# A change to a kernel

A Trainium2 kernel in raw Bass for eight cores. Each change is traced through the code before it is run; then its result is given, and at the end why.

## The inputs

From the reference program:

~~~python
kernel_name = 'mk_adj_preln_d1_adj_r2_3d3795'
_drawn_inputs = setup_inputs
def setup_inputs(seed: int=0):
    np.random.seed(seed)
    _w = jnp.asarray
    def _rec_inputs():
        import jax
        import jax.numpy as jnp
        _gk = jax.random.key(seed)
        x = -1.394e-06 + 0.9999 * jax.random.normal(jax.random.fold_in(_gk, 1), (8192, 256), jnp.float32)
        _a = jax.random.bernoulli(jax.random.fold_in(_gk, 2), 0.000488281, (8192, 8192))
        _a = jnp.logical_or(_a, jnp.swapaxes(_a, -1, -2))
        _a = jnp.logical_or(_a, jnp.eye(8192, dtype=bool))
        adj = _a.astype(jnp.int32)
        return (x, adj)
    x, adj = _rec_inputs()
    def _L0_gnn_setup():
        import jax, jax.numpy as jnp
        import numpy as np
        N = 4096
        IN_F = 256
        OUT_F = 256
        ALPHA = 0.2
        NEG_BIG = -9000000000000000.0
        key = jax.random.key(seed)
        k1, k2, k3, k4 = jax.random.split(key, 4)
        adjacency = jax.random.randint(k1, (N, N), 0, 2, dtype=jnp.int32)
        features = jax.random.normal(k2, (N, IN_F), dtype=jnp.float32)
        W = jax.random.normal(k3, (IN_F, OUT_F), dtype=jnp.float32) * (1.0 / np.sqrt(IN_F))
        attn = jax.random.normal(k4, (2 * OUT_F, 1), dtype=jnp.float32) * 0.05
        return {'adjacency': adjacency, 'features': features, 'W': W, 'attn': attn}
    _L0_gnn_all = _L0_gnn_setup()
    _L0_gnn_in = {k: v for k, v in _L0_gnn_all.items() if k in ('W', 'attn')}
    del _L0_gnn_all
    return {'x': x, 'adj': adj, 'L0_gnn_W': _L0_gnn_in['W'], 'L0_gnn_attn': _L0_gnn_in['attn']}
def setup_inputs(seed=0):
    import zlib
    import numpy as np
    out = dict(_drawn_inputs(seed))
    spreads = {}
    factors = {}
    for name, (base, spread) in spreads.items():
        noise = np.random.default_rng([zlib.crc32(name.encode()), seed]).standard_normal(out[name].shape)
        drawn = base * np.exp(spread * noise) if base else spread * noise
        out[name] = jnp.asarray(drawn.astype(out[name].dtype))
    for name, factor in factors.items():
        out[name] = (out[name] * factor).astype(out[name].dtype)
    return out
~~~

## The kernel

This version passes the check below. Parts that the changes do not touch are left out, as marked.

~~~python
import math
from contextlib import ExitStack
import numpy as np
import concourse.bass as bass
import concourse.mybir as mybir
FP32 = mybir.dt.float32
FP16 = mybir.dt.float16
BF16 = mybir.dt.bfloat16
I32 = mybir.dt.int32
ALU = mybir.AluOpType
ACT = mybir.ActivationFunctionType
AX = mybir.AxisListType
CORES = 8
PART = 128
N, F, O = 8192, 256, 256
ROWS = N // CORES
OWN = ROWS // PART
TILES = N // PART
GROUP = OWN
GROUPS = TILES // GROUP
KC = F // PART
PAIR = 2
PAIRS = TILES // PAIR
SLOPE = 0.2
LN_EPS = 1e-5
MASKED = 9e15
WEIGHT_SCALE = 64.0
VALUE_SCALE = 1024.0
SCORE_MOST = 5.9
SCORE_LEAST = -7.7
RDEN_MOST = 1.0
W_SCALE = 2.0
W_SQUARES_MOST, W_SQUARES_LEAST = 2.0 ** 28, 0.5
EDGE = 2.0 ** 96
REST_BITS = 13
X_RING, ADJ_RING, MASK_RING, WORD_RING, VALUE_RING = 2, 4, 6, 8, 3
MASK_LEAD = 4
HELD, HELD_BEFORE, HELD_BEFORE_FIRST = 5, 1, 3
W_LAG = 2
W_PAIR, W_HIGH_IN, W_REST_IN = 12, 4, 5
BY_ACT = (2,) + (4,) * (GROUPS - 1)
ACT_OUTS = 6
NORM_STEPS = 2
PACK_STEPS = 3
WARM_FIRST, WARM_SECOND, WARM_THIRD = 15, 26, 5
CHUNK = 1024
CHUNKS = N // CHUNK
FOURS = TILES // 4
def build_program(nc):
    x_own_dram = nc.dram_tensor("x_own_pairs", [GROUP // 2, PART, 2, F], FP32, kind="ExternalInput").ap()
    x_dram = nc.dram_tensor("x_nodes", [GROUPS - 1, PART, GROUP, F], FP32, kind="ExternalInput").ap()
    adj_dram = nc.dram_tensor("adj_columns", [PAIRS, PART, PAIR, ROWS], I32, kind="ExternalInput").ap()
    adj_row_dram = nc.dram_tensor("adj_rows", [OWN, PART, N], I32, kind="ExternalInput").ap()
    w_dram = nc.dram_tensor("w_rows", [PART, KC, O], FP32, kind="ExternalInput").ap()
    score_dram = nc.dram_tensor("w_columns_attn", [PART, KC * F + 2 * KC], FP32, kind="ExternalInput").ap()
    out_dram = nc.dram_tensor("out_rows", [OWN, PART, O], FP32, kind="ExternalOutput").ap()
    s2_dram = nc.dram_tensor("s2_row", [TILES, PART], FP32, kind="Internal").ap()
    ctx = ExitStack()
    with ctx:
        def sb(name, shape, dt):
            return ctx.enter_context(nc.sbuf_tensor(name, shape, dt))
        def sem(name):
            return ctx.enter_context(nc.semaphore(name))
# ... lines 64 to 76 left out
        stats = sb("stats", [PART, TILES, 6], FP32)
# ... lines 78 to 114 left out
        WORDS = {"x": X_RING * GROUP * F, "centred": 2 * GROUP * F, "adj": ADJ_RING * PAIR * ROWS,
                 "mask": MASK_RING * ROWS // 2, "word": WORD_RING * ROWS,
                 "value": VALUE_RING * GROUP * (F + 2)}
        GENERAL = TILES * F + 2 * N + 4 * CHUNK + 2 * 4 * PART
# ... lines 119 to 123 left out
        def part_of(name):
            return arena[:, start[name]:start[name] + WORDS[name]]
# ... lines 126 to 132 left out
        HIGH, REST = 0, 1
# ... lines 134 to 145 left out
        def high_half(words):
            return words.bitcast(FP16).rearrange("p (t two) -> p t two", two=2)[:, :, 1]
        def rest_half(words):
            return words.bitcast(FP16).rearrange("p (t two) -> p t two", two=2)[:, :, 0]
        acc = [ctx.enter_context(nc.psum_tensor(f"acc{t}", [PART, 512], FP32)) for t in range(OWN)]
# ... lines 151 to 167 left out
        stats_done = sem("stats_done")
        aggregated = sem("aggregated")
# ... lines 170 to 184 left out
        scale_ready = sem("scale_ready")
        high_ready = sem("high_ready")
        value_ready = sem("value_ready")
        mask_ready = sem("mask_ready")
# ... lines 189 to 236 left out
        def x_tile(j):
            return x_own[:, j, :] if j < GROUP else x_ring[:, (j // GROUP - 1) % X_RING, j % GROUP, :]
        def group_of(n):
            return slice(n * GROUP, (n + 1) * GROUP)
        def load_flag(eng):
            eng.wait_ge(over_ready, 1)
            return eng.value_load(over_any[0:1, 0:1], min_val=0, max_val=1)
        def in_general(eng, flag, hinted, general):
            eng.wait_ge(out_stored, 16 * OWN)
            name = f"general_{eng.engine.value}"
            eng.br_eq(flag, 0, on_true=name + "_end", on_false=name).branch_hint(hinted, "LikelyTaken")
            with nc.body(name, valid_engines=[eng.engine]):
                general()
                eng.br(name + "_end")
            nc.switch_bb(name + "_end")
        def act_measured(n):
            return sum(BY_ACT[:n])
        PARTS = ((0, 2), (2, 4), (4, 8), (8, 12), (12, 16)) + tuple((n * GROUP, (n + 1) * GROUP) for n in range(2, GROUPS))
        PART_STARTS = {first: p for p, (first, _) in enumerate(PARTS)}
        def tiles_of(p):
            return slice(*PARTS[p])
        def last_part(n):
            return n + 3
        def chain_before(n):
            return 2 * NORM_STEPS + 5 * PACK_STEPS + (n - 2) * (NORM_STEPS + PACK_STEPS)
        def chain_normed(p):
            norms = (2, 2, 2, 3, 4)[p] if p < 5 else (p - 2) * NORM_STEPS
            return p * PACK_STEPS + norms
        FIRST_STEPS = (GROUP - BY_ACT[0]) // 2
        VALUES_IN = ((0, 1), (2,), (3,), (4,), (5,), (6,), (7,), ())
        HIGHS_IN = (((),) * GROUP,) + (((0, 1, 2), (3,), (), (4, 5), (6,), (7,), (), ()),) \
            + (((0, 1, 2), (3,), (4,), (5,), (6,), (7,), (), ()),) * (GROUPS - 2)
        HIGHS_FIRST = ((), (4,), (5,), (6,), (7,), (), (), ())
        ACT_SQUARES_FIRST = ((), (0, 1), (2, 3), (), (), (), (), ())
        CENTRED_SECOND = ((4, 5), (6, 7)) + ((),) * (GROUP - 2)
        ACT_MEASURED_IN = (((),) * GROUP,) + (((0,), (1,), (2,), (3,), (), (), (), ()),) * (GROUPS - 1)
        MEASURED_IN = (((), (), (), (), (), (), (4, 5, 6, 7), ()),) \
            + (((4,), (5,), (6,), (7,), (), (), (), ()),) * (GROUPS - 1)
        OWN_DOTTED_BEFORE, OWN_DOTTED_AT = (2, 3), ((), (4, 5), (6, 7)) + ((),) * (GROUP - 3)
        SCORED_AT, OWN_SCORED_AT, PACK_AT, NORM_FIRST_AT, SCORED_FIRST_AT = 1, 2, 3, 5, 6
        SCORED_SECOND_AT, PACK_SECOND_AT = 2, 3
        CENTRED_IN = ((), (), (), (0, 1), (2, 3), (4, 5), (6, 7), ())
        DOTTED_SECOND = ((), (4, 5), (6, 7)) + ((),) * (GROUP - 3)
        DOTTED_IN = (((), (), (), (), (0, 1), (2, 3), (), ()),) \
            + (((), (), (), (), (0, 1), (2, 3), (4, 5), (6, 7)),) * (GROUPS - 1)
        block = ctx.enter_context(nc.Block())
        @block.sync
        def _(sync):
            def load_second(half):
                tiles = slice(half * GROUP // 2, (half + 1) * GROUP // 2)
                sync.dma_start(x_ring[:, 0, tiles, :], x_dram[0][:, tiles, :]).then_inc(x_second[half], 16)
            def load_x(n):
                if n - X_RING == 1:
                    sync.wait_ge(second_centred, GROUP // 2)
                if n - X_RING >= 1:
                    sync.wait_ge(centred_ready, (n - X_RING + 1) * GROUP - GROUP // 2)
                sync.dma_start(x_ring[:, (n - 1) % X_RING, :, :], x_dram[n - 1]).then_inc(x_loaded[(n - 1) % X_RING], 16)
            def load_adj(m):
                if m >= ADJ_RING:
                    sync.wait_ge(mask_ready, (m - ADJ_RING + 1) * PAIR)
                sync.dma_start(adj_ring[:, m % ADJ_RING, :, :], adj_dram[m]).then_inc(adj_loaded[m % ADJ_RING], 16)
            def load_first_adj(k):
                sync.dma_start(adj_ring[:, 0, k, :], adj_dram[0][:, k, :]).then_inc(adj_first[k], 16)
            for i in range(GROUP // 2):
                sync.dma_start(x_own[:, 2 * i:2 * i + 2, :], x_own_dram[i]).then_inc(x_first[i], 16)
            load_first_adj(0)
            load_second(0)
            load_first_adj(1)
            load_adj(1)
            load_second(1)
            per_group = GROUP // PAIR
            for m in range(2, PAIRS):
                if m == W_PAIR:
                    sync.dma_start(w_sb[:, :, :], w_dram).then_inc(w_loaded, 16)
                if m == PAIRS // 2:
                    hinted = sync.mark_branch_hint_location()
                load_adj(m)
                if m % per_group == 1 and 2 <= m // per_group + 1 < GROUPS:
                    load_x(m // per_group + 1)
            for t in range(OWN):
                sync.wait_ge(out_ready, t + 1)
                sync.dma_start(out_dram[t], out_rows[:, t, :]).then_inc(out_stored, 16)
            flag = load_flag(sync)
            def general():
                for i in range(GROUP // 2):
                    sync.dma_start(g_feat[:, 2 * i:2 * i + 2, :], x_own_dram[i]).then_inc(g_x_loaded, 16)
                for n in range(1, GROUPS):
                    sync.dma_start(g_feat[:, group_of(n), :], x_dram[n - 1]).then_inc(g_x_loaded, 16)
                sync.wait_ge(g_s2T_ready, 1)
                sync.dma_start(s2_dram, s2T[:, :]).then_inc(g_s2_stored, 16)
                sync.wait_ge(g_s2_stored, 16)
                s2_row = s2_dram.rearrange("(one t) p -> one (t p)", one=1)
                sync.dma_start(g_s2, s2_row.to_broadcast([PART, N])).then_inc(g_s2_loaded, 16)
                for t in range(OWN):
                    for c in range(CHUNKS):
                        n = CHUNKS * t + c
                        if n:
                            sync.wait_ge(g_adj_read, n)
# ... lines 335 to 340 left out
        def _(pool):
# ... lines 342 to 349 left out
            def centre_second(k):
                pool.wait_ge(act_mean_ready, act_measured(1) + k + 1)
                j = GROUP + k
                pool.tensor_scalar(centred[:, 1, k, :], x_tile(j), neg_mean[:, j:j + 1], 0.0, ALU.add, ALU.max) \
                    .then_inc(second_centred, 1)
            def root(first, end, step):
                pool.wait_ge(chain_step, step)
                pool.tensor_tensor(rstd[:, first:end], var_eps[:, first:end], neg_half[:, 0:end - first], ALU.pow) \
                    .then_inc(rstd_ready, 1)
# ... lines 359 to 363 left out
            root(*PARTS[4], chain_normed(4))
            for n in range(2, GROUPS):
                root(n * GROUP, (n + 1) * GROUP, chain_before(n) + NORM_STEPS)
        @block.scalar
        def _(act):
            def make_mask(j):
                m = j // PAIR
                if m == 0:
                    act.wait_ge(adj_first[j], 16)
                elif j % PAIR == 0:
                    act.wait_ge(adj_loaded[m % ADJ_RING], 16 * (m // ADJ_RING + (1 if m % ADJ_RING else 0)))
                if j >= MASK_RING:
                    act.wait_ge(word_ready, j - MASK_RING + 1)
                nc.scalar.activation(mask[:, j % MASK_RING, :], adj_ring[:, m % ADJ_RING, j % PAIR, :], ACT.Relu,
                                     scale=EDGE).then_inc(mask_ready, 1)
            def mean_by_act(n, k):
                if n == 0:
                    act.wait_ge(x_first[k // 2], 16)
                elif n == 1:
                    act.wait_ge(x_second[k // (GROUP // 2)], 16)
                elif k == 0:
                    act.wait_ge(x_loaded[(n - 1) % X_RING], 16 * (n // X_RING))
                j, count = n * GROUP + k, act_measured(n) + k
                if count >= ACT_OUTS:
                    act.wait_ge(act_squares_ready, count - ACT_OUTS + 1)
                nc.scalar.activation(act_out[:, count % ACT_OUTS, :], x_tile(j), ACT.Copy, scale=-1.0 / F,
                                     accum_out=neg_mean[:, j:j + 1]).then_inc(act_mean_ready, 1)
            def squares_by_act(n, k):
                j, count = n * GROUP + k, act_measured(n) + k
                act.wait_ge(act_mean_ready, count + 1)
                nc.scalar.activation(act_out[:, count % ACT_OUTS, :], x_tile(j), ACT.Square, bias=neg_mean[:, j:j + 1],
                                     accum_out=sum_sq[:, j:j + 1]).then_inc(act_squares_ready, 1)
            def centre(n, k):
                if k < BY_ACT[n]:
                    act.wait_ge(act_mean_ready, act_measured(n) + k + 1)
                elif n == 0:
                    act.wait_ge(mean_ready, (k - BY_ACT[0]) // 2 + 1)
                elif k == BY_ACT[n]:
                    act.wait_ge(mean_ready, FIRST_STEPS + n)
                if n >= 2 and k == 0:
                    act.wait_ge(value_ready, (n - 1) * GROUP)
                j = n * GROUP + k
                nc.scalar.activation(centred[:, n % 2, k, :], x_tile(j), ACT.Relu, bias=neg_mean[:, j:j + 1]) \
                    .then_inc(centred_ready, 1)
            def exps(p):
                act.wait_ge(s2_ready, p + 1)
                nc.scalar.activation(u_all[:, tiles_of(p)], s2_all[:, tiles_of(p)], ACT.Exp,
                                     bias=ln_weight[:, 0:1], scale=1.0 - SLOPE).then_inc(exp_ready, 1)
                nc.scalar.activation(d_all[:, tiles_of(p)], s2_all[:, tiles_of(p)], ACT.Exp,
                                     bias=ln_value[:, 0:1], scale=SLOPE).then_inc(exp_ready, 1)
            def value_high(n, k):
                j = n * GROUP + k
                if j in PART_STARTS:
                    act.wait_ge(scale_ready, PART_STARTS[j] + 1)
                if n >= VALUE_RING:
                    act.wait_ge(word_used, j - VALUE_RING * GROUP + 1)
                nc.scalar.activation(values[:, n % VALUE_RING, k, HIGH, 0:F], centred[:, n % 2, k, :], ACT.Copy,
                                     scale=value_scale[:, j:j + 1]).then_inc(high_ready, 1)
            def keep_wa():
                act.wait_ge(wa_done, 2)
                nc.scalar.activation(wa_bc[:, :], ps_wa[1], ACT.Copy).then_inc(wa_ready, 1)
            def keep_r(half):
                rows = slice(half * ROWS // 2, (half + 1) * ROWS // 2)
                act.wait_ge(r_spread, half + 1)
                nc.scalar.activation(r_bc[:, rows], ps_r[half][:, :], ACT.Copy).then_inc(r_ready, 1)
            act.dma_start(score_sb[:, :], score_dram).then_inc(attn_loaded, 16)
            for k in range(BY_ACT[0]):
                mean_by_act(0, k)
            for k in range(BY_ACT[0]):
                squares_by_act(0, k)
            for k in range(GROUP):
                centre(0, k)
            keep_wa()
            make_mask(0)
            act.wait_ge(const_ready, 6)
            act.wait_ge(s1_ready, 1)
            nc.scalar.activation(r_own[:, :], s1_own[:, :], ACT.Exp, bias=ln_weight[:, 0:1], scale=SLOPE - 1.0) \
                .then_inc(r_exp_ready, 1)
            mean_by_act(1, 0)
            mean_by_act(1, 1)
            exps(0)
            keep_r(0)
            value_high(0, 0)
            keep_r(1)
            value_high(0, 1)
            exps(1)
            make_mask(1)
            make_mask(2)
            value_high(0, 2)
            value_high(0, 3)
            mean_by_act(1, 2)
            make_mask(3)
            exps(2)
            mean_by_act(1, 3)
            for g in range(GROUPS):
                n = g + 1
                if g == GROUPS // 2:
                    hinted = act.mark_branch_hint_location()
                for k in range(GROUP):
                    j = g * GROUP + k
                    if g == 0:
                        for i in HIGHS_FIRST[k]:
                            value_high(0, i)
                        for i in ACT_SQUARES_FIRST[k]:
                            squares_by_act(1, i)
                        if k == SCORED_FIRST_AT:
                            exps(3)
                        make_mask(j + MASK_LEAD)
                        continue
                    if g == W_HIGH_IN and k == GROUP - 1:
                        act.wait_ge(w_loaded, 16)
                        nc.scalar.activation(w_high[:, :, :], w_sb[:, :, :], ACT.Copy, scale=W_SCALE) \
                            .then_inc(w_high_ready, 1)
                    if n < GROUPS:
                        for i in ACT_MEASURED_IN[g][k]:
                            mean_by_act(n, i)
                    if g == 1 and k == SCORED_SECOND_AT + 1:
                        exps(4)
                    for i in HIGHS_IN[g][k]:
                        value_high(g, i)
                    if n < GROUPS:
                        for i in ACT_MEASURED_IN[g][k]:
                            squares_by_act(n, i)
                        if g == 1:
                            for i in CENTRED_SECOND[k]:
                                centre(1, i)
                        for i in CENTRED_IN[k]:
                            centre(n, i)
                        if k == GROUP - 1:
                            exps(last_part(n))
                    if j + MASK_LEAD < TILES:
                        make_mask(j + MASK_LEAD)
            def mean_of(t):
                act.wait_ge(rden_ready, t + 1)
                if t >= 2:
                    act.wait_ge(mean_T_done, t - 1)
                nc.scalar.activation(mean_rows[:, t % 2, :], acc[t][:, 0:F], ACT.Copy, scale=rden[:, t:t + 1]) \
                    .then_inc(mean_rows_ready, 1)
            def keep_high(t):
                act.wait_ge(mean_T_done, t + 1)
                if t >= 2:
                    act.wait_ge(h_done, t - 1)
                nc.scalar.activation(mean_high[:, t % 2, :], acc[t][:, 0:KC * PART], ACT.Copy, scale=1.0 / W_SCALE) \
                    .then_inc(mean_high_ready, 1)
            def elu_neg(t):
                act.wait_ge(h_done, t + 1)
                if t >= 2:
                    act.wait_ge(out_ready, t - 1)
                nc.scalar.activation(neg_part[:, t % 2, :], ps_h[t], ACT.Relu, scale=-1.0) \
                    .then_inc(neg_ready, 1)
            def elu_exp(t):
                act.wait_ge(neg_ready, t + 1)
                nc.scalar.activation(exp_part[:, t % 2, :], neg_part[:, t % 2, :], ACT.Exp, scale=-1.0) \
                    .then_inc(exp_part_ready, 1)
# ... lines 518 to 530 left out
            def general():
                act.wait_ge(g_x_loaded, 16 * (GROUPS - 1 + GROUP // 2))
                act.wait_ge(g_shift_ready, 1)
                for j in range(TILES):
                    last = nc.scalar.activation(g_feat[:, j, :], g_feat[:, j, :], ACT.Relu, bias=shift[:, j:j + 1],
                                                scale=rstd[:, j:j + 1])
                last.then_inc(g_feat_ready, 1)
                for t in range(OWN):
                    act.wait_ge(g_max_ready, t + 1)
# ... lines 540 to 549 left out
        def _(dve):
            def measure(n, k):
                j = n * GROUP + k
                if n == 0 and k % 2 == 0:
                    dve.wait_ge(x_first[k // 2], 16)
                if n == 1:
                    dve.wait_ge(x_second[k // (GROUP // 2)], 16)
                elif n > 1 and k == BY_ACT[n]:
                    dve.wait_ge(x_loaded[(n - 1) % X_RING], 16 * (n // X_RING))
                nc.vector.bn_stats(stats[:, j, :], x_tile(j)).then_inc(stats_done, 1)
            def means(first, end, step):
                groups_begun = (end - 1) // GROUP + 1
                dve.wait_ge(stats_done, end - act_measured(groups_begun))
                for j in range(first, end):
                    last = nc.vector.bn_aggr(mean_var[:, j, :], stats[:, j, :])
                last.then_inc(aggregated, 1)
                dve.wait_ge(aggregated, step + 1)
                nc.vector.tensor_scalar(neg_mean[:, first:end], mean_var[:, first:end, 0], -1.0, None, ALU.mult) \
                    .then_inc(mean_ready, 1)
            def means_of_group(n):
                means(n * GROUP + BY_ACT[n], (n + 1) * GROUP, FIRST_STEPS + n - 1)
            def norm_step(n, i):
                g = group_of(n)
                act_tiles = slice(n * GROUP, n * GROUP + BY_ACT[n])
                dve_tiles = slice(n * GROUP + BY_ACT[n], (n + 1) * GROUP)
                if i == 0:
                    dve.wait_ge(act_squares_ready, act_measured(n + 1))
                else:
                    dve.wait_ge(aggregated, FIRST_STEPS + n)
                if i == 0:
                    op = nc.vector.tensor_scalar(var_eps[:, act_tiles], sum_sq[:, act_tiles], 1.0 / F, LN_EPS,
                                                 ALU.mult, ALU.add)
                elif i == 1:
                    op = nc.vector.tensor_scalar(var_eps[:, dve_tiles], mean_var[:, dve_tiles, 1], LN_EPS, None,
                                                 ALU.add)
                op.then_inc(chain_step, 1)
            def dot(n, k, wa, raw, dotted, place):
                j = n * GROUP + k
                if n == 1 and k < GROUP // 2:
                    dve.wait_ge(second_centred, k + 1)
                else:
                    dve.wait_ge(centred_ready, j + 1 - (GROUP // 2 if n > 0 else 0))
                nc.vector.scalar_tensor_tensor(out=dot_out[:, place, :], in0=centred[:, n % 2, k, :], scalar=1.0,
                                               in1=wa, op0=ALU.mult, op1=ALU.mult,
                                               accum_out=raw[:, j:j + 1]).then_inc(dotted, 1)
            def dot_s2(n, k):
                if n == 0:
                    dve.wait_ge(s1_dotted, k + 1)
                else:
                    dve.wait_ge(s2_dotted, (n - 1) * GROUP + k + 1)
                dot(n, k, wa_bc[:, :], raw_s2, s2_dotted, k)
            def finish_s2(p):
                dve.wait_ge(s2_dotted, PARTS[p][1])
                dve.wait_ge(rstd_ready, max(p - 1, 1))
                nc.vector.tensor_tensor(s2_all[:, tiles_of(p)], raw_s2[:, tiles_of(p)], rstd[:, tiles_of(p)],
                                        ALU.mult).then_inc(s2_ready, 1)
            def cut(high, whole):
                return nc.vector.tensor_scalar(high.bitcast(I32), whole.bitcast(I32), REST_BITS, REST_BITS,
                                               ALU.logical_shift_right, ALU.logical_shift_left)
            def pack(p):
                tiles = tiles_of(p)
                n, k = PARTS[p][0] // GROUP, PARTS[p][0] % GROUP
                column = values[:, n % VALUE_RING, k:k + PARTS[p][1] - PARTS[p][0], :, F]
                dve.wait_ge(exp_ready, 2 * p + 2)
                cut(u_high[:, tiles], u_all[:, tiles]).then_inc(chain_step, 1)
                nc.vector.tensor_tensor(value_scale[:, tiles], rstd[:, tiles], d_all[:, tiles], ALU.mult) \
                    .then_inc(scale_ready, 1)
                if n >= VALUE_RING:
                    dve.wait_ge(word_used, (n - VALUE_RING + 1) * GROUP)
                nc.vector.tensor_copy(column[:, :, HIGH], d_all[:, tiles]).then_inc(chain_step, 1)
                dve.wait_ge(chain_step, chain_normed(p) + 1)
                nc.vector.tensor_copy(high_half(u_word[:, tiles]), u_high[:, tiles]).then_inc(u_word_ready, 1)
                nc.vector.tensor_tensor(rest_half(u_word[:, tiles]), u_all[:, tiles], u_high[:, tiles], ALU.subtract) \
                    .then_inc(u_word_ready, 1)
                dve.wait_ge(chain_step, chain_normed(p) + 2)
                nc.vector.tensor_tensor(column[:, :, REST], d_all[:, tiles], column[:, :, HIGH], ALU.subtract) \
                    .then_inc(chain_step, 1)
            def value_rest(n, k):
                j = n * GROUP + k
                if j in PART_STARTS:
                    dve.wait_ge(chain_step, chain_normed(PART_STARTS[j]) + PACK_STEPS)
                dve.wait_ge(high_ready, j + 1)
                nc.vector.scalar_tensor_tensor(out=values[:, n % VALUE_RING, k, REST, 0:F],
                                               in0=centred[:, n % 2, k, :], scalar=value_scale[:, j:j + 1],
                                               in1=values[:, n % VALUE_RING, k, HIGH, 0:F],
                                               op0=ALU.mult, op1=ALU.subtract).then_inc(value_ready, 1)
            def weigh(j, rows=slice(0, ROWS), ready=word_ready):
                if j in PART_STARTS:
                    dve.wait_ge(u_word_ready, 2 * PART_STARTS[j] + 2)
                dve.wait_ge(mask_ready, j + 1)
                if j >= WORD_RING:
                    dve.wait_ge(word_used, j - WORD_RING + 1)
                nc.vector.scalar_tensor_tensor(out=word[:, j % WORD_RING, rows], in0=r_bc[:, rows],
                                               scalar=u_word[:, j:j + 1], in1=mask[:, j % MASK_RING, rows],
                                               op0=ALU.max, op1=ALU.min).then_inc(ready, 1)
            def square_w():
                dve.wait_ge(w_loaded, 16)
                nc.vector.scalar_tensor_tensor(out=w_rest[:, :, :], in0=w_sb[:, :, :], scalar=1.0, in1=w_sb[:, :, :],
                                               op0=ALU.mult, op1=ALU.mult,
                                               accum_out=extremes[:, 4:5]).then_inc(w_squared, 1)
            def rest_of_w():
                dve.wait_ge(w_squared, 1)
                dve.wait_ge(w_high_ready, 1)
                nc.vector.scalar_tensor_tensor(out=w_rest[:, :, :], in0=w_sb[:, :, :], scalar=W_SCALE,
                                               in1=w_high[:, :, :], op0=ALU.mult,
                                               op1=ALU.subtract).then_inc(w_rest_ready, 1)
            def dot_s1(k):
                if k == 0:
                    dve.wait_ge(wa_done, 1)
                dot(0, k, ps_wa[0], raw_s1, s1_dotted, k)
            for i in range(FIRST_STEPS):
                first = BY_ACT[0] + 2 * i
                measure(0, first)
                measure(0, first + 1)
                if i > 0:
                    means(first - 2, first, i - 1)
            means(GROUP - 2, GROUP, FIRST_STEPS - 1)
            for i in range(NORM_STEPS):
                norm_step(0, i)
            for k in range(GROUP):
                dot_s1(k)
# ... lines 671 to 673 left out
            dve.wait_ge(wa_ready, 1)
            dot_s2(0, 0)
            dve.wait_ge(r_exp_ready, 1)
            cut(r_high[:, :], r_own[:, :]).then_inc(r_high_ready, 1)
# ... lines 678 to 681 left out
            for k in range(1, PARTS[0][1]):
                dot_s2(0, k)
            finish_s2(0)
            for i in OWN_DOTTED_BEFORE:
                dot_s2(0, i)
            finish_s2(1)
            pack(0)
            def last_scores(n):
                for i in DOTTED_IN[n - 1][GROUP - 1]:
                    dot_s2(n, i)
                finish_s2(last_part(n))
            for g in range(GROUPS):
                n = g + 1
                more = n < GROUPS
                if g == GROUPS // 2:
                    hinted = dve.mark_branch_hint_location()
                for k in range(GROUP):
                    if more and k == GROUP - 1 and g > 0:
                        last_scores(n)
                    if g == 0 and k == 0:
                        dve.wait_ge(r_ready, 1)
                        weigh(0, slice(0, ROWS // 2), first_half_ready)
                        dve.wait_ge(r_ready, 2)
                        weigh(0, slice(ROWS // 2, ROWS))
                    else:
                        weigh(g * GROUP + k)
                    if n > 1 and more and k == GROUP // 2:
                        means_of_group(n)
                    if g > 0 and more and k == GROUP // 2:
                        norm_step(n, 0)
                        norm_step(n, 1)
                    if g == 0:
                        if k == SCORED_AT:
                            pack(1)
                        for i in OWN_DOTTED_AT[k]:
                            dot_s2(0, i)
                        if k == OWN_SCORED_AT:
                            finish_s2(2)
                        if k == PACK_AT:
                            pack(2)
                        if k == NORM_FIRST_AT:
                            norm_step(1, 0)
                        if k == SCORED_FIRST_AT:
                            finish_s2(3)
                    if g == 1:
                        for i in DOTTED_SECOND[k]:
                            dot_s2(1, i)
                        if k == SCORED_SECOND_AT:
                            finish_s2(4)
                        if k == PACK_SECOND_AT:
                            pack(4)
                    if more:
                        for i in MEASURED_IN[g][k]:
                            measure(n, i)
                    for i in VALUES_IN[k]:
                        value_rest(g, i)
                    if g == W_REST_IN and k == 0:
                        square_w()
                    if g == W_REST_IN and k == 1:
                        rest_of_w()
                    if more and k < GROUP - 1:
                        for i in DOTTED_IN[g][k]:
                            dot_s2(n, i)
                    if g == 0 and k == GROUP - 1:
                        pack(3)
                        means_of_group(1)
                        norm_step(1, 1)
                    if more and g > 0 and k == GROUP - 1:
                        pack(last_part(n))
            def denominator(t):
                dve.wait_ge(row_summed, t + 1)
                nc.vector.reciprocal(rden[:, t:t + 1], acc[t][:, F:F + 1]).then_inc(rden_ready, 1)
            def keep_rest(t):
                dve.wait_ge(mean_high_ready, t + 1)
                if t >= 2:
                    dve.wait_ge(h_done, t - 1)
                nc.vector.scalar_tensor_tensor(out=mean_rest[:, t % 2, :], in0=acc[t][:, 0:KC * PART],
                                               scalar=1.0 / W_SCALE, in1=mean_high[:, t % 2, :], op0=ALU.mult,
                                               op1=ALU.subtract).then_inc(mean_rest_ready, 1)
            def add_x(t):
                dve.wait_ge(neg_ready, t + 1)
                nc.vector.scalar_tensor_tensor(out=x_plus[:, t % 2, :], in0=ps_h[t], scalar=0.0,
                                               in1=x_own[:, t, :], op0=ALU.max, op1=ALU.add).then_inc(x_plus_ready, 1)
            def finish_rows(t):
                dve.wait_ge(x_plus_ready, t + 1)
                dve.wait_ge(exp_part_ready, t + 1)
                nc.vector.scalar_tensor_tensor(out=out_rows[:, t, :], in0=exp_part[:, t % 2, :], scalar=-1.0,
                                               in1=x_plus[:, t % 2, :], op0=ALU.add, op1=ALU.add).then_inc(out_ready, 1)
            def check_scores():
                nc.vector.tensor_reduce(extremes[:, 0:1], s2_all[:, :], op=ALU.max, axis=AX.X).then_inc(check_step, 1)
                nc.vector.tensor_reduce(extremes[:, 1:2], s2_all[:, :], op=ALU.min, axis=AX.X).then_inc(check_step, 1)
                nc.vector.tensor_reduce(extremes[:, 2:3], s1_own[:, :], op=ALU.min, axis=AX.X).then_inc(check_step, 1)
                dve.wait_ge(check_step, 3)
                dve.wait_ge(w_squared, 1)
                for i, of, limit, op in ((0, 0, SCORE_MOST, ALU.is_le), (1, 1, SCORE_LEAST, ALU.is_ge),
                                         (2, 2, -SCORE_MOST, ALU.is_ge), (4, 4, W_SQUARES_MOST, ALU.is_le),
                                         (5, 4, W_SQUARES_LEAST, ALU.is_ge)):
                    nc.vector.tensor_scalar(within[:, i:i + 1], extremes[:, of:of + 1], limit, None, op) \
                        .then_inc(check_step, 1)
            def check_rows():
                dve.wait_ge(rden_ready, OWN)
                nc.vector.tensor_reduce(extremes[:, 3:4], rden[:, :], op=ALU.max, axis=AX.X).then_inc(check_step, 1)
                dve.wait_ge(check_step, 9)
                nc.vector.tensor_scalar(within[:, 3:4], extremes[:, 3:4], RDEN_MOST, None, ALU.is_le) \
                    .then_inc(check_step, 1)
                dve.wait_ge(check_step, 10)
                nc.vector.tensor_reduce(all_within[:, :], within[:, :], op=ALU.min, axis=AX.X).then_inc(within_ready, 1)
# ... lines 789 to 808 left out
            def general():
# ... lines 810 to 813 left out
                def scores(t, c):
# ... lines 815 to 817 left out
                    if n:
                        dve.wait_ge(g_step, 3 * n)
                    if c == 0 and t > 0:
                        dve.wait_ge(g_summed, FOURS * t)
                    nc.vector.tensor_scalar(g_edge, g_adj, 0.0, 0.5, ALU.is_gt, ALU.subtract).then_inc(g_adj_read, 1)
                    nc.vector.tensor_scalar(g_raw, g_s2[:, columns], s1_own[:, t:t + 1], None, ALU.add) \
                        .then_inc(g_step, 1)
                    dve.wait_ge(g_step, 3 * n + 1)
# ... lines 826 to 831 left out
                for t in range(OWN):
# ... lines 833 to 853 left out
                    nc.vector.scalar_tensor_tensor(out=x_plus[:, 0, :], in0=acc[3][:, 0:O], scalar=0.0,
                                                   in1=x_own[:, t, :], op0=ALU.max, op1=ALU.add).then_inc(g_xp_ready, 1)
                    dve.wait_ge(g_xp_ready, t + 1)
                    dve.wait_ge(g_exp_ready, t + 1)
                    if t > 0:
                        dve.wait_ge(g_out_stored, 16 * t)
                    nc.vector.scalar_tensor_tensor(out=out_rows[:, 0, :], in0=exp_part[:, 0, :], scalar=-1.0,
                                                   in1=x_plus[:, 0, :], op0=ALU.add, op1=ALU.add) \
                        .then_inc(g_out_ready, 1)
            in_general(dve, flag, hinted, general)
        @block.tensor
        def _(pe):
            def keep_clock_up(n):
                for _ in range(n):
                    nc.tensor.matmul(acc[OWN - 1][:, 0:PART], ones[:, :], ones[:, :], start=True, stop=True)
# ... lines 869 to 871 left out
            for a in range(2):
                for c in range(KC):
                    last = nc.tensor.matmul(ps_wa[a],
                                            attn_col[:, c, a:a + 1].to_broadcast([PART, PART]), wT_sb[:, c, :],
                                            start=(c == 0), stop=(c == KC - 1))
                last.then_inc(wa_done, 1)
            keep_clock_up(WARM_SECOND)
            pe.wait_ge(const_ready, 6)
            pe.wait_ge(r_word_ready, 2)
            for t in range(OWN):
                last = nc.tensor.transpose(ps_r[t // 4][:, t % 4 * PART:(t % 4 + 1) * PART],
                                           r_word[:, t:t + 1].to_broadcast([PART, PART]), ident[:, :])
                if t % 4 == 3:
                    last.then_inc(r_spread, 1)
            keep_clock_up(WARM_THIRD)
            def add(j, t, of=("high", "rest")):
                n, k = j // GROUP, j % GROUP
                rows = slice(t * PART, (t + 1) * PART)
                high = weight_parts[:, j % WORD_RING, 1, rows]
                rest = weight_parts[:, j % WORD_RING, 0, rows]
                value_high = values[:, n % VALUE_RING, k, HIGH, 0:F + 1]
                value_rest = values[:, n % VALUE_RING, k, REST, 0:F + 1]
                sums = acc[t][:, 0:F + 1]
                if "high" in of:
                    nc.tensor.matmul(sums, high, value_high, start=(j == 0), stop=False)
                    last = nc.tensor.matmul(sums, rest, value_high, start=False, stop=False)
                if "rest" in of:
                    last = nc.tensor.matmul(sums, high, value_rest, start=False, stop=(j == TILES - 1))
                return last
            for j in range(TILES - HELD):
                if j == TILES // 2:
                    hinted = pe.mark_branch_hint_location()
                if j == 0:
                    pe.wait_ge(first_half_ready, 1)
                    pe.wait_ge(high_ready, 1)
                    pe.wait_ge(chain_step, NORM_STEPS + PACK_STEPS)
                    for t in range(OWN):
                        if t == OWN // 2:
                            pe.wait_ge(word_ready, 1)
                        add(j, t, ("high",))
                else:
                    pe.wait_ge(word_ready, j + 1)
                pe.wait_ge(value_ready, j + 1)
                for t in range(OWN):
                    last = add(j, t, ("rest",) if j == 0 else ("high", "rest"))
                last.then_inc(word_used, 1)
            def transpose_means(t):
                pe.wait_ge(mean_rows_ready, t + 1)
                for c in range(KC):
                    last = nc.tensor.transpose(acc[t][:, c * PART:(c + 1) * PART],
                                               mean_rows[:, t % 2, c * PART:(c + 1) * PART], ident[:, :])
                last.then_inc(mean_T_done, 1)
            def apply_w(t):
                if t == 0:
                    pe.wait_ge(w_rest_ready, 1)
                pe.wait_ge(mean_high_ready, t + 1)
                for c in range(KC):
                    nc.tensor.matmul(ps_h[t], mean_high[:, t % 2, c * PART:(c + 1) * PART], w_rest[:, c, :],
                                     start=(c == 0), stop=False)
                for c in range(KC):
                    nc.tensor.matmul(ps_h[t], mean_high[:, t % 2, c * PART:(c + 1) * PART], w_high[:, c, :],
                                     start=False, stop=False)
                pe.wait_ge(mean_rest_ready, t + 1)
                for c in range(KC):
                    last = nc.tensor.matmul(ps_h[t], mean_rest[:, t % 2, c * PART:(c + 1) * PART], w_high[:, c, :],
                                            start=False, stop=(c == KC - 1))
                last.then_inc(h_done, 1)
            def add_held(t, first, end):
                for j in range(TILES - HELD + first, TILES - HELD + end):
                    if t == 0:
                        pe.wait_ge(word_ready, j + 1)
                        pe.wait_ge(value_ready, j + 1)
                    last = add(j, t)
                if end == HELD:
                    last.then_inc(row_summed, 1)
            add_held(0, 0, HELD)
            for t in range(1, OWN):
                before = HELD_BEFORE_FIRST if t <= W_LAG else HELD_BEFORE
                add_held(t, 0, before)
                transpose_means(t - 1)
# ... lines 952 to 961 left out
            def general():
# ... lines 963 to 965 left out
                def transpose_w(t, q):
                    if FOURS * t + q >= 2:
                        pe.wait_ge(g_wT_ready, FOURS * t + q - 1)
                    for j in range(4):
                        at = (4 * q + j) * PART
                        last = nc.tensor.transpose(acc[1 + q % 2][:, j * PART:(j + 1) * PART], g_score[:, at:at + PART],
                                                   ident[:, :])
                    last.then_inc(g_wT_done, 1)
                for t in range(OWN):
                    pe.wait_ge(g_w_ready, t + 1)
# ... lines 976 to 978 left out
                    for q in range(FOURS):
# ... lines 980 to 982 left out
                        for j in range(4):
                            node = 4 * q + j
                            last = nc.tensor.matmul(acc[0][:, 0:F], g_wT[:, q % 2, j * PART:(j + 1) * PART],
                                                    g_feat[:, node, :], start=(node == 0), stop=(node == TILES - 1))
                        last.then_inc(g_summed, 1)
                    pe.wait_ge(g_mean_ready, t + 1)
                    if t > 0:
                        pe.wait_ge(g_out_ready, t)
                    for c in range(KC):
                        last = nc.tensor.transpose(acc[3][:, c * PART:(c + 1) * PART],
                                                   mean_rows[:, 0, c * PART:(c + 1) * PART], ident[:, :])
                    last.then_inc(g_meanT_done, 1)
                    pe.wait_ge(g_meanT_ready, t + 1)
                    for c in range(KC):
                        last = nc.tensor.matmul(acc[3][:, 0:O], mean_T[:, c * PART:(c + 1) * PART], w_sb[:, c, :],
                                                start=(c == 0), stop=(c == KC - 1))
                    last.then_inc(g_h_done, 1)
            in_general(pe, flag, hinted, general)
def kernel(x, adj, L0_gnn_W, L0_gnn_attn):
# ... lines 1002 to 1010 left out
    for core in range(CORES):
# ... lines 1012 to 1014 left out
        in_maps.append({
            "x_own_pairs": np.ascontiguousarray(x[own].reshape(GROUP // 2, 2, PART, F).transpose(0, 2, 1, 3)),
            "x_nodes": np.ascontiguousarray(x[nodes[ROWS:]].reshape(GROUPS - 1, GROUP, PART, F).transpose(0, 2, 1, 3)),
            "adj_columns": np.ascontiguousarray(adj_own.T.reshape(PAIRS, PAIR, PART, ROWS).transpose(0, 2, 1, 3)),
            "adj_rows": np.ascontiguousarray(adj_own.reshape(OWN, PART, N)),
            "w_rows": w_rows, "w_columns_attn": w_columns_attn,
# ... lines 1021 to 1026 left out
~~~

## The check

Each version is built for the chip and then run in the instruction-level simulator with its race detector on. The run must end, and the outputs must be finite and agree with the reference within bounds. A version can fail by a data race, a semaphore race, a deadlock, NaN or inf, wrong values, a read of memory that it has not written, or a refusal by the build. The simulator fills memory that was never written with NaN and refuses most reads of bytes that still belong to an earlier tile. The race detector takes semaphore waits and drains, with what follows from them, as order. Queue order serves between TensorE's matmuls and transposes, except in the row-tile case below; on another engine it does not order a compute instruction's write after an earlier compute instruction's read, whatever the distance. It also counts as data races, when nothing orders them, two engines on one PSUM bank and 32-partition quadrant, reads included; two matmuls from different row tiles of one tiling mode into one bank and quadrant; and two Pool instructions in which different Q7 cores both read or both write the same 16 partitions, the cores being counted from each operand's start partition. A wait on an engine's compute instruction covers its earlier compute instructions. Most reads of SBUF or PSUM bytes last written under another tensor's name are refused, padding included.

## Change 1, to the kernel above

~~~diff
--- before.py
+++ after.py
@@ -263,21 +263,23 @@
             norms = (2, 2, 2, 3, 4)[p] if p < 5 else (p - 2) * NORM_STEPS
             return p * PACK_STEPS + norms
         FIRST_STEPS = (GROUP - BY_ACT[0]) // 2
+        VALUES_FIRST = ((0,), (2,), (3,), (4,), (5,), (6,), (7,), ())
         VALUES_IN = ((0, 1), (2,), (3,), (4,), (5,), (6,), (7,), ())
         HIGHS_IN = (((),) * GROUP,) + (((0, 1, 2), (3,), (), (4, 5), (6,), (7,), (), ()),) \
             + (((0, 1, 2), (3,), (4,), (5,), (6,), (7,), (), ()),) * (GROUPS - 2)
         HIGHS_FIRST = ((), (4,), (5,), (6,), (7,), (), (), ())
         ACT_SQUARES_FIRST = ((), (0, 1), (2, 3), (), (), (), (), ())
-        CENTRED_SECOND = ((4, 5), (6, 7)) + ((),) * (GROUP - 2)
+        CENTRED_SECOND = ((), (4, 5, 6, 7)) + ((),) * (GROUP - 2)
         ACT_MEASURED_IN = (((),) * GROUP,) + (((0,), (1,), (2,), (3,), (), (), (), ()),) * (GROUPS - 1)
-        MEASURED_IN = (((), (), (), (), (), (), (4, 5, 6, 7), ()),) \
+        MEASURED_IN = (((),) * GROUP,) \
             + (((4,), (5,), (6,), (7,), (), (), (), ()),) * (GROUPS - 1)
         OWN_DOTTED_BEFORE, OWN_DOTTED_AT = (2, 3), ((), (4, 5), (6, 7)) + ((),) * (GROUP - 3)
         SCORED_AT, OWN_SCORED_AT, PACK_AT, NORM_FIRST_AT, SCORED_FIRST_AT = 1, 2, 3, 5, 6
         SCORED_SECOND_AT, PACK_SECOND_AT = 2, 3
         CENTRED_IN = ((), (), (), (0, 1), (2, 3), (4, 5), (6, 7), ())
-        DOTTED_SECOND = ((), (4, 5), (6, 7)) + ((),) * (GROUP - 3)
-        DOTTED_IN = (((), (), (), (), (0, 1), (2, 3), (), ()),) \
+        DOTTED_LAST = (2, 3)
+        DOTTED_SECOND = ((), (), (4, 5, 6, 7)) + ((),) * (GROUP - 3)
+        DOTTED_IN = (((), (), (), (), (), (0, 1), (), ()),) \
             + (((), (), (), (), (0, 1), (2, 3), (4, 5), (6, 7)),) * (GROUPS - 1)
         block = ctx.enter_context(nc.Block())
         @block.sync
@@ -300,12 +302,13 @@
             for i in range(GROUP // 2):
                 sync.dma_start(x_own[:, 2 * i:2 * i + 2, :], x_own_dram[i]).then_inc(x_first[i], 16)
             load_first_adj(0)
+            load_first_adj(1)
             load_second(0)
-            load_first_adj(1)
             load_adj(1)
+            load_adj(2)
             load_second(1)
             per_group = GROUP // PAIR
-            for m in range(2, PAIRS):
+            for m in range(3, PAIRS):
                 if m == W_PAIR:
                     sync.dma_start(w_sb[:, :, :], w_dram).then_inc(w_loaded, 16)
                 if m == PAIRS // 2:
@@ -439,20 +442,20 @@
             act.wait_ge(s1_ready, 1)
             nc.scalar.activation(r_own[:, :], s1_own[:, :], ACT.Exp, bias=ln_weight[:, 0:1], scale=SLOPE - 1.0) \
                 .then_inc(r_exp_ready, 1)
-            mean_by_act(1, 0)
-            mean_by_act(1, 1)
+            make_mask(1)
             exps(0)
             keep_r(0)
             value_high(0, 0)
             keep_r(1)
             value_high(0, 1)
             exps(1)
-            make_mask(1)
             make_mask(2)
+            mean_by_act(1, 0)
+            mean_by_act(1, 1)
             value_high(0, 2)
             value_high(0, 3)
+            make_mask(3)
             mean_by_act(1, 2)
-            make_mask(3)
             exps(2)
             mean_by_act(1, 3)
             for g in range(GROUPS):
@@ -477,8 +480,6 @@
                     if n < GROUPS:
                         for i in ACT_MEASURED_IN[g][k]:
                             mean_by_act(n, i)
-                    if g == 1 and k == SCORED_SECOND_AT + 1:
-                        exps(4)
                     for i in HIGHS_IN[g][k]:
                         value_high(g, i)
                     if n < GROUPS:
@@ -487,6 +488,8 @@
                         if g == 1:
                             for i in CENTRED_SECOND[k]:
                                 centre(1, i)
+                            if k == SCORED_SECOND_AT:
+                                exps(4)
                         for i in CENTRED_IN[k]:
                             centre(n, i)
                         if k == GROUP - 1:
@@ -705,6 +708,8 @@
                         weigh(0, slice(ROWS // 2, ROWS))
                     else:
                         weigh(g * GROUP + k)
+                    if g == 0 and k == 1:
+                        value_rest(0, 1)
                     if n > 1 and more and k == GROUP // 2:
                         means_of_group(n)
                     if g > 0 and more and k == GROUP // 2:
@@ -722,6 +727,8 @@
                         if k == NORM_FIRST_AT:
                             norm_step(1, 0)
                         if k == SCORED_FIRST_AT:
+                            for i in DOTTED_LAST:
+                                dot_s2(1, i)
                             finish_s2(3)
                     if g == 1:
                         for i in DOTTED_SECOND[k]:
@@ -733,8 +740,13 @@
                     if more:
                         for i in MEASURED_IN[g][k]:
                             measure(n, i)
-                    for i in VALUES_IN[k]:
+                    for i in VALUES_FIRST[k] if g == 0 else VALUES_IN[k]:
                         value_rest(g, i)
+                    if g == 1 and k == 0:
+                        for i in range(BY_ACT[1], GROUP):
+                            measure(1, i)
+                        means_of_group(1)
+                        norm_step(1, 1)
                     if g == W_REST_IN and k == 0:
                         square_w()
                     if g == W_REST_IN and k == 1:
@@ -744,8 +756,6 @@
                             dot_s2(n, i)
                     if g == 0 and k == GROUP - 1:
                         pack(3)
-                        means_of_group(1)
-                        norm_step(1, 1)
                     if more and g > 0 and k == GROUP - 1:
                         pack(last_part(n))
             def denominator(t):
@@ -911,9 +921,13 @@
                         add(j, t, ("high",))
                 else:
                     pe.wait_ge(word_ready, j + 1)
+                if j == 1:
+                    pe.wait_ge(high_ready, 2)
+                    for t in range(OWN):
+                        add(j, t, ("high",))
                 pe.wait_ge(value_ready, j + 1)
                 for t in range(OWN):
-                    last = add(j, t, ("rest",) if j == 0 else ("high", "rest"))
+                    last = add(j, t, ("rest",) if j <= 1 else ("high", "rest"))
                 last.then_inc(word_used, 1)
             def transpose_means(t):
                 pe.wait_ge(mean_rows_ready, t + 1)
~~~

### Trace

1. The hunks, in the diff's order.
- Tables: `VALUES_FIRST` is new. `CENTRED_SECOND` puts tiles 4-7 at k=1. `MEASURED_IN[0]` becomes empty. `DOTTED_LAST` is new. `DOTTED_SECOND` and `DOTTED_IN[0]` shift.
- Sync: `load_first_adj(1)` moves ahead of `load_second(0)`, `load_adj(2)` leaves the loop, and the loop starts at 3.
- ACT prologue: masks 1 and 3 and the means of group 1 change places.
- ACT, g=1: `exps(4)` moves from the top of k=3 to k=2, after the centring.
- DVE: `value_rest(0, 1)` comes right after `weigh(1)`. `dot_s2(1, 2)` and `dot_s2(1, 3)` come before `finish_s2(3)`.
- DVE, g=1, k=0: `measure(1, 4..7)`, `means_of_group(1)` and `norm_step(1, 1)` arrive there. The latter two leave the end of g=0.
- PE: for j=1 the high products are issued before the `value_ready` wait.

2. Sync queue. `load_adj(1)` and `load_adj(2)` have m < 4, so they take no wait and write ring slots 1 and 2, incrementing `adj_loaded[1]` and `adj_loaded[2]`. The loop from 3 reaches m=5 and calls `load_x(2)` as before; m=12 and m=32 still fall in it. Each m is loaded once. This closes.

3. ACT prologue. Masks are made in the order 0, 1, 2, 3. `make_mask(1)` waits `adj_first[1]` 16; `make_mask(2)` waits `adj_loaded[1]` 16, and that wait precedes `make_mask(3)`. Is the order of `act_mean_ready` kept? It counts (0,0), (0,1), then (1,0) to (1,3), with counts 2 to 5. None reaches `ACT_OUTS` = 6, so no slot is reused. The Pool wait `act_measured(1) + k + 1` is 3 to 6 and matches.

4. DVE, g=0. `value_ready` order: `value_rest(0,0)` at k=0, (0,1) after `weigh(1)`, then (0,2) from `VALUES_FIRST[1]`, up to (0,7) at k=6. The count stays j+1. `value_rest(0,1)` waits `high_ready` 2, which ACT gives in its prologue after `keep_r(1)`.
`s2_dotted`: group 0 gives 8, `DOTTED_IN[0][5]` gives (1,0) and (1,1), reaching 10, and `DOTTED_LAST` at k=6 gives 12. `finish_s2(3)` waits `PARTS[3][1]` = 12. Good. `dot_s2(1,2)` waits `second_centred` 3, which rests on ACT's mean of (1,2) in the prologue.

5. `chain_step`. Two norms make 2, pack(0) 5, pack(1) 8, pack(2) 11, `norm_step(1,0)` at k=5 12, pack(3) 15. pack(3) uses `chain_normed(3)` = 9+3 = 12, so its waits of 13 and 14 name its own steps. `norm_step(1,1)` at g=1, k=0 makes 16, and `chain_normed(4)` = 12+4 = 16 is what `root(*PARTS[4], ...)` waits for. pack(4) comes at k=3, after it. The numbers hold.

6. DVE, g=1, k=0, in code order. The body first runs `weigh(8)`. Then `for i in MEASURED_IN[g][k]: measure(n, i)` runs with n=2 and `MEASURED_IN[1][0]` = (4,), so `measure(2, 4)` is issued. Then come `value_rest(1,0)` and `value_rest(1,1)`, and only then `measure(1, 4)` to `measure(1, 7)`, followed by `means_of_group(1)`.
Does the count in `means` still name the right instruction? `means(12, 16, 3)` waits `stats_done >= end - act_measured(groups_begun)`, with groups_begun = 15//8 + 1 = 2 and `act_measured(2)` = 2+4 = 6, so the threshold is 10.
Increments of `stats_done`: group 0 gives 6; `measure(2,4)` makes 7; `measure(1,4)` 8; `measure(1,5)` 9; `measure(1,6)` 10; `measure(1,7)` 11. The wait of 10 is met by `measure(1,6)`. The earlier code had group 1's measures at g=0, k=6, before any of group 2, so 10 was `measure(1,7)` there.

7. Does anything else order `measure(1,7)` with its reader? It writes `stats[:, 15, :]`, and `nc.vector.bn_aggr(mean_var[:, j, :], stats[:, j, :])` at j=15 reads it. Between them stand the wait of 10 and the `bn_aggr` of 12, 13 and 14, with no further wait or drain. The wait covers `measure(1,6)` and earlier instructions. The Trainium skill on VectorE says the per-op DRAIN is no data-visibility fence and a same-engine read after write needs a semaphore. In silicon intervening ops might hide it, but the detector counts only semaphore waits and explicit drains. The later `aggregated` wait comes after the read. So the write and read of `stats[:, 15, :]` are unordered, on every schedule.

8. Later means. `means_of_group(2)` at g=1, k=4 waits 24-10 = 14. By then 6+4+4 = 14 measures have been issued, so the count names the last one. Only group 1 is off. `aggregated` goes 3 to 4 and `norm_step(1,1)` waits 4, which is right. No increment comes from another engine, so the wait is short by one and not ambiguous.

9. Could a deadlock come first? `measure(2,4)` needs `x_loaded[1]` 16 from `load_x(2)`, which waits for nothing from X slots and follows `load_adj(5)`, satisfied by masks 2 and 3. `value_rest(1,1)` needs `high_ready` 10, from ACT g=1, k=0, whose `scale_ready` 4 is from pack(3). ACT's `centre(1,4)` at k=1 waits `mean_ready` 4, given by DVE at k=0. `exps(4)` at k=2 waits `s2_ready` 5; DVE dots 12-15 at its k=2 after `centred_ready` 9 to 12, then runs `finish_s2(4)` with `rstd_ready` 3. ACT's `value_high(1,4)` at k=3 waits `scale_ready` 5 from pack(4), whose `exp_ready` 10 is from `exps(4)`. No cycle.

10. PE, j=1. The high products read `values[:, 0, 1, HIGH, 0:F+1]`. Columns 0 to 255 are covered by `high_ready` 2. Column F belongs to `PARTS[0]` = (0, 2), copied by pack(0) and covered by the `chain_step` 5 wait at j=0. The word is covered by `word_ready` 2. No `start` is set at j=1, and the rest product follows in the same bank on the same queue. This closes.

11. Weighing. Loads, mask order, chain counts and the PE split hold. The certain fault is the `stats_done` wait of 10 in `means_of_group(1)`, which the earlier-issued `measure(2,4)` makes one short, leaving `bn_aggr` of tile 15 unordered after its `bn_stats`. The forecast is a data race in SBUF on `stats`.

Verdict before the run: it fails with a data race (chance of passing: 4 in 100).

### Result

The version failed with a data race.

~~~text
RaceCondition: Single-core race (core 0)
READ(stats) without proper synchronization with prior op WRITE(stats) which is DVE instruction #95, but this READ is only synchronized with DVE instructions through #94.
Prior Instruction I-1327 : DVE BNStats wait:S[x_second1]>=16 out=[dt.float32@stats_set+90:[[384, 128], [1, 6]]] in=[dt.float32@arena_set+1792:[[37888, 128], [1, 256]]]  update:S[stats_done]++1
Current Instruction I-1332 : DVE BNStatsAggregate out=[dt.float32@mean_var_set+30:[[128, 128], [1, 2]]] in=[dt.float32@stats_set+90:[[384, 128], [1, 6]]]  update:S[aggregated]++1
~~~

## Trying a fix

Step 6 found this fault. The message's DVE instruction #95 is `measure(1, 7)`, writing `stats` tile 15; #94 is `measure(1, 6)`, the tenth `stats_done` increment. Issuing `measure(2, 4)` after group 1's measures restores the count of 10 while leaving their new place intact.

~~~diff
--- before.py
+++ after.py
@@ -273,5 +273,6 @@
         ACT_MEASURED_IN = (((),) * GROUP,) + (((0,), (1,), (2,), (3,), (), (), (), ()),) * (GROUPS - 1)
         MEASURED_IN = (((),) * GROUP,) \
-            + (((4,), (5,), (6,), (7,), (), (), (), ()),) * (GROUPS - 1)
+            + (((), (4, 5), (6,), (7,), (), (), (), ()),) \
+            + (((4,), (5,), (6,), (7,), (), (), (), ()),) * (GROUPS - 2)
         OWN_DOTTED_BEFORE, OWN_DOTTED_AT = (2, 3), ((), (4, 5), (6, 7)) + ((),) * (GROUP - 3)
         SCORED_AT, OWN_SCORED_AT, PACK_AT, NORM_FIRST_AT, SCORED_FIRST_AT = 1, 2, 3, 5, 6
~~~

At g=1, k=0 the increments now run 7 to 10 for tiles 12 to 15, so the wait of 10 covers all four. Tiles (2, 4) and (2, 5) follow at k=1, and 14 is still reached before `means_of_group(2)` at k=4. The first of them keeps its `x_loaded` wait. Chain, value and score counts stay unchanged. The remaining risk is a second fault in the reordered prologue or an omitted Pool line. Chance of passing: 90 in 100.

The patched version passed the check.

The run confirms that the new issue order clears the reported race and that no second fault shows in the check; the patched version was not run on a chip. The patch cures the fault: the wait of 10 now names `measure(1, 7)`. It gives up `measure(2, 4)` at k=0 and issues it at k=1 beside `measure(2, 5)`. Moving the group 1 measures ahead of the `MEASURED_IN` loop would be another place to mend.

## Why change 1 failed

A wait on `stats_done` covers only the measures issued up to the count it names. On DVE the check takes semaphore waits and drains as order, as its description says; the intervening ops do not count. In the passing kernel all of group 1's measures came at g=0, k=6, ahead of any of group 2.

The Trainium skill on VectorE says the per-op DRAIN does not make a same-engine read after write safe, yet measured that one intervening DVE op removed the stale read. Three `bn_aggr` stand between here, so a chip would likely read correct data; that was not run for these instructions.

The trace in hindsight. The forecast of a data race on `stats` was right, and steps 6 and 7 decided it.

Step 2 is false in "m=12 and m=32 still fall in it": `PAIRS` is 64/2 = 32, so the loop ends at 31, and the hint is taken at `PAIRS // 2` = 16. Nothing rests on it.

The counts of steps 4, 5 and 8 hold when recomputed: 12 for `s2_dotted`, 12 and 16 for `chain_normed`, 14 for group 2. The patched version keeps the loads, mask order, `value_rest` order and PE split unchanged, so its pass settles those doubts for the check.

To carry over. When instructions that increment a shared counting semaphore are moved past others that increment it, recount every wait on it in the new issue order and check that the number still names the last producer of the data read, or, where that producer is a compute instruction, the increment of a later compute instruction on the same engine that does not itself need the wait to pass.
